# A change to a kernel

A Trainium2 kernel in raw Bass. Each change is traced through the code before it is run; then its result is given, and at the end why.

## The inputs

From the reference program:

~~~python
kernel_name = 'mk_adaln_ffn_d2_seqx_r8_0a114b'
~~~

The reference program's inputs, by name, type and shape:

~~~text
x: float32 [32, 32, 256]
cond_2048: float32 [32, 256]
L0_cond_b: float32 [256]
L0_ffn_attn_norm_w: float32 [256]
L0_ffn_q_w: float32 [2048, 256]
L0_ffn_k_w: float32 [512, 256]
L0_ffn_v_w: float32 [512, 256]
L0_ffn_o_w: float32 [256, 2048]
L0_ffn_q_norm_w: float32 [128]
L0_ffn_k_norm_w: float32 [128]
L0_ffn_ffn_norm_w: float32 [256]
L0_ffn_gate_w: float32 [8, 256]
L0_ffn_wg: float32 [8, 176, 256]
L0_ffn_wu: float32 [8, 176, 256]
L0_ffn_wd: float32 [8, 256, 176]
L1_cond_ada_w: float32 [256, 1536]
L1_cond_ada_b: float32 [1536]
L1_cond_qkv_w: float32 [256, 6144]
L1_cond_qkv_b: float32 [6144]
L1_cond_out_w: float32 [2048, 256]
L1_cond_out_b: float32 [256]
L1_cond_ffn_w1: float32 [256, 1024]
L1_cond_ffn_b1: float32 [1024]
L1_cond_ffn_w2: float32 [1024, 256]
L1_cond_ffn_b2: float32 [256]
L1_ffn_A: float32 [8, 64, 256]
L1_ffn_B: float32 [8, 256, 64]
L1_ffn_Wr: float32 [8, 256]
L1_ffn_br: float32 [8]
~~~

## The kernel

This version passes the check below. Parts that the changes do not touch are left out, as marked.

~~~python
from contextlib import ExitStack
import numpy as np
import concourse.bass as bass
from concourse import mybir
ALU = mybir.AluOpType
ACT = mybir.ActivationFunctionType
F32 = mybir.dt.float32
U32 = mybir.dt.uint32
F32R = mybir.dt.float32r
AX_X = mybir.AxisListType.X
P = 128
D = 256
DH = 128
DK = D // P
BATCH, SEQ = 32, 32
TOK = BATCH * SEQ
TILES = TOK // P
BT = P // SEQ
HQ, HKV = 16, 4
REP = HQ // HKV
BANK = 512
CHUNKS = TOK // BANK
CB = BANK // SEQ
CT = BANK // P
# ... lines 25 to 28 left out
MI = EI // P
GROUPS = HQ // 4
MLP = 4 * D
MM = MLP // P
RANK = 64
ER = NE * RANK
MR = ER // P
NADA = 6 * DK
# ... lines 37 to 41 left out
SS = 3
# ... lines 43 to 55 left out
def build_program(nc, x_tok, x_T, cond_T, cols, consts, rope_w, w_qkv0, w_o0, w_gate0, w_moe, w_ada,
                  w_attn1, w_ffn1, w_lora, w_r, out):
    with ExitStack() as ctx:
        def sb(name, shape, dt=F32):
            return ctx.enter_context(nc.sbuf_tensor(name, shape, dt))
        def sem(name):
            return ctx.enter_context(nc.semaphore(name))
# ... lines 63 to 68 left out
        ada = sb("ada", [P, NADA, BATCH])
        xT = sb("xT", [P, DK, TOK])
        yT = sb("yT", [P, DK, TOK])
# ... lines 72 to 78 left out
        strm_hi = sb("strm_hi", [P, SS, 4, P], F32R)
        strm_lo = sb("strm_lo", [P, SS, 4, P], F32R)
        raw_s = sb("raw_s", [P, SS * STREAM])
        work = sb("work", [P, 9728])
        bd = sb("bd", [P, 2, 16, BT, SEQ])
        pT = sb("pT", [P, HQ, SEQ])
        sm_s = sb("sm_s", [P, 16, SEQ])
        sm_e = sb("sm_e", [P, 16, SEQ])
# ... lines 87 to 100 left out
        ps = ctx.enter_context(nc.psum_tensor("ps", [P, 8, BANK], F32))
        comb_dram = nc.dram_tensor("comb_dram", [2, NE, TOK], F32, kind="Internal").ap()
        def c_(name, k=0, n=1):
            return col[:, COLS[name][0] + k:COLS[name][0] + k + n]
# ... lines 105 to 115 left out
        def carve(sizes):
            at, found = 0, []
# ... lines 118 to 124 left out
        PAIR = 2
# ... lines 126 to 143 left out
        qT1, kT1 = carve([4 * BANK, 4 * BANK])
        v1_ = work[:, 8 * BANK:16 * BANK]
        v1 = v1_.rearrange("p (r t n) -> p r t n", r=2, t=CT)
# ... lines 147 to 162 left out
        def flat(ap):
            return ap.rearrange("p a b -> p (a b)")
        def f32(ap):
            return ap.bitcast(F32)
        def batches(ap, n):
            return ap.rearrange("p (b l) -> p b l", b=n)
        def over(ap, n):
            return ap.unsqueeze(len(ap.shape)).broadcast_to([*ap.shape, n])
# ... lines 171 to 190 left out
        s_out1 = sem("out1")
# ... lines 192 to 202 left out
        s_piece_hi = sem("piece_hi")
        s_slice_hi = sem("slice_hi")
        s_squares = sem("squares")
        s_yrstd = sem("yrstd")
        s_s0_taken = sem("s0_taken")
# ... lines 208 to 214 stand in the diff
        s_ln2st = sem("ln2st")
        s_l2rstd = sem("l2rstd")
        s_xturn = sem("xturn")
        s_toep = sem("toep")
        s_y_act = sem("y_act")
# ... lines 220 to 242 left out
        s_xT1_copied = sem("xT1_copied")
        s_s1 = sem("s1")
        s_q1_copied = sem("q1_copied")
        s_pv1 = sem("pv1")
        s_pv1_hi = sem("pv1_hi")
        s_s1_shifted = sem("s1_shifted")
# ... lines 249 to 269 left out
        s_ada_ready = sem("ada_ready")
# ... lines 271 to 277 left out
        s_x1_ready = sem("x1_ready")
        s_z_ready = sem("z_ready")
        s_xn1_ready = sem("xn1_ready")
        s_pv1_lo = sem("pv1_lo")
# ... lines 282 to 286 left out
        s_bd1 = sem("bd1")
# ... lines 288 to 294 left out
        QK = NPROJ - 1
        ORDER = (QK - 1, *range(QK - 1), QK)
        QK_BANK = (2, 3, 0, 1, 2)
        Y_FIRST, Y_REST = slice(0, 2), slice(2, TILES)
        U = GROUPS * CHUNKS
# ... lines 300 to 303 left out
        HD = DH // 2
# ... lines 305 to 311 left out
        def parts_of(n, f):
# ... lines 313 to 315 left out
            return strm_hi[:, f % SS], strm_lo[:, f % SS]
        def conv_out(q, b, tiles):
            c, s = divmod(q, PAIR)
            rows = slice(SEQ * b, SEQ * (b + 1))
            src = ps[SEQ * q:SEQ * (q + 1), 4:8, :].rearrange("p e (i t b) -> p e i t b", i=SEQ // 2, b=BT)
            dst = hid[rows].rearrange("p t (e s i c) -> p s c e i t", e=4, s=PAIR, c=2)
            return dst[:, s, c, :, :, tiles], src[:, :, :, tiles, b]
# ... lines 323 to 328 stand in the diff
            return (s_out1, 4 * (u + 1)) if s == 3 else (s_proj1, 12 * u + 4 * (s + 1))
        @block.sync
        def _(sp):
            sp.dma_start(col[:], cols).then_inc(ld_cols, 16)
            sp.dma_start(cst[:], consts).then_inc(ld_consts, 16)
            sp.dma_start(xT[:], x_T).then_inc(ld_x, 16)
# ... lines 335 to 353 left out
            def spread(dst, layer, m, width, done_sem, s=slice(0, TOK)):
                lo, at = m * P, 0
                parts = []
                while at < P:
                    e = (lo + at) // width
                    n = min(P - at, (e + 1) * width - lo - at)
                    parts.append((e, at, n))
                    at += n
                if len(parts) == 1:
                    e, at, n = parts[0]
                    parts = [(e, 0, n // 2), (e, n // 2, n - n // 2)]
                for e, at, n in parts:
                    sp.dma_start(dst[at:at + n, :], comb_dram[layer, e:e + 1, s].broadcast_to([n, s.stop - s.start])).then_inc(done_sem, 16)
# ... lines 367 to 388 left out
            for f in range(SS, MM + MR - 1):
                sp.wait_ge(s_slice_lo, MI + f - SS + 1)
                src = w_ffn1[f] if f < MM else w_lora[f - MM]
                sp.dma_start(raw_t[:, f % SS, 0:2 * D], src).then_inc(ld_slice[f % SS], 16)
# ... lines 393 to 405 left out
        def _(pool):
            G = nc.gpsimd
            done = [0]
            def link(ins):
                done[0] += 1
                ins.then_inc(s_pool_chain, 1)
                pool.wait_ge(s_pool_chain, done[0])
            def inv_root(dst, src, n, scale, eps, done_sem):
                link(G.tensor_scalar(dst, src, scale, eps, ALU.mult, ALU.add))
                G.tensor_tensor(dst, dst, half[:, 0:n], ALU.pow).then_inc(done_sem, 1)
            def piece_lo(i, raw, slot):
                pool.wait_ge(s_piece_hi, i + 1)
                G.tensor_tensor(flat(w_lo[:, slot]), raw, flat(f32(w_hi[:, slot])),
                                ALU.subtract).then_inc(s_piece_lo, 1)
            def slice_lo(n, f, parts, last=True):
                pool.wait_ge(s_slice_hi, n + 1)
                hi, lo = parts_of(n, f)
                ins = G.tensor_tensor(flat(lo[:, 0:parts, :]), raw_t[:, f % SS, 0:parts * P],
                                      flat(f32(hi[:, 0:parts, :])), ALU.subtract)
                if last:
                    ins.then_inc(s_slice_lo, 1)
            link(G.memset(half[:], -0.5))
            pool.wait_ge(s_toep, BT)
            for i in range(NPROJ):
                piece_lo(i, raw0(i), i)
            def stats0(t):
# ... lines 432 to 435 left out
                for a, n in ((0, HKV), (HKV, HQ)):
# ... lines 437 to 440 left out
                    dst = nrt[:, t % 2, a:a + n]
                    link(G.tensor_scalar(dst, ssq[:, t % 2, a:a + n], r, r, ALU.mult, ALU.mult))
                    link(G.tensor_scalar(dst, dst, 1.0 / DH, 1e-6, ALU.mult, ALU.add))
                    link(G.tensor_tensor(dst, dst, half[:, 0:n], ALU.pow))
                    G.tensor_scalar(nrm[:, t % 2, a:a + n], dst, r, 1.0 if a == 0 else DH ** -0.5,
# ... lines 446 to 454 stand in the diff
            def moe_slice_lo(f):
                slice_lo(f, f, 4, last=False)
                G.tensor_tensor(down_lo[:, f % SS, :], raw_t[:, f % SS, 2 * D:3 * D], f32(down_hi[:, f % SS, :]),
                                ALU.subtract).then_inc(s_slice_lo, 1)
            for f in range(SS):
# ... lines 460 to 464 left out
            def mod_lo(n, t, src, done_sem):
                pool.wait_ge(s_mod_hi, n + 1)
                G.tensor_tensor(act_lo[:, :, t * P:(t + 1) * P], src.rearrange("p (m n) -> p m n", m=DK),
                                f32(act_hi[:, :, t * P:(t + 1) * P]), ALU.subtract).then_inc(done_sem, 1)
            for c in range(CHUNKS):
                for t in range(c * CT, (c + 1) * CT + 2):
# ... lines 471 to 473 left out
                    if t >= c * CT + 2:
                        mod_lo(t - 2, t - 2, mt[:, t % 2, :], s_xn1_ready)
# ... lines 476 to 493 left out
            G.tensor_tensor(flat(strm_lo[:, MM % SS, 2:4, :]), raw_t[:, 0, 2 * D:3 * D],
                            flat(f32(strm_hi[:, MM % SS, 2:4, :])), ALU.subtract).then_inc(s_slice_lo, 1)
# ... lines 496 to 498 left out
        def _(act):
            A = nc.scalar.activation
            squares = [0]
            def square(src, n, total):
                if squares[0] >= 3:
                    act.wait_ge(s_squares, squares[0] - 2)
                A(junk[:, squares[0] % 3, 0:n], src, ACT.Square, accum_out=total).then_inc(s_squares, 1)
                squares[0] += 1
            def piece_hi(i, raw_slot, slot):
                act.wait_ge(ld_piece[raw_slot], 16 * ((i - NPROJ) // RAWS + 2))
                A(flat(w_hi[:, slot]), raw_p[:, raw_slot, :], ACT.Copy).then_inc(s_piece_hi, 1)
            def slice_hi(n, f, parts, last=True):
                uses = f // SS + 1 if n < MI else (MI - 1 - f % SS) // SS + 1 + f // SS + 1
                act.wait_ge(ld_slice[f % SS], 16 * uses)
                ins = A(flat(parts_of(n, f)[0][:, 0:parts, :]), raw_t[:, f % SS, 0:parts * P], ACT.Copy)
                if last:
                    ins.then_inc(s_slice_hi, 1)
            def moe_slice_hi(f):
                slice_hi(f, f, 4, last=False)
                A(down_hi[:, f % SS, :], raw_t[:, f % SS, 2 * D:3 * D], ACT.Copy).then_inc(s_slice_hi, 1)
# ... lines 519 to 522 left out
            act.dma_start(shifts[SEQ * (BT - 1):P, 0:run - SEQ], flat_w(BT - 1, run - SEQ)).then_inc(ld_shifts, 16)
            edge_w = bass.AP(tensor=cols.tensor, offset=cols.offset + (P - 1) * NCOLS + COLS["convw"][0] + SEQ,
                             ap=[[1, SEQ], [1, SEQ]])
            act.dma_start(shifts[SEQ * (BT - 1):P, run - SEQ:run], edge_w).then_inc(ld_shifts, 16)
            def piece0_hi(i):
                act.wait_ge(ld_piece[i] if i < RAWS else ld_late[i - RAWS], 16)
                A(flat(w_hi[:, i]), raw0(i), ACT.Copy).then_inc(s_piece_hi, 1)
            def take_conv(tiles):
                for q in range(PAIR):
                    for b in range(BT):
                        A(*conv_out(q, b, tiles), ACT.Copy).then_inc(s_y_act, 1)
            def take_y(t):
                act.wait_ge(s_ytok_T, t + 1)
                for m in range(DK):
                    A(act_hi[:, m, t * P:(t + 1) * P], ps[:, Y_BANK, m * P:(m + 1) * P], ACT.Copy,
                      scale=c_("anw", m)).then_inc(s_yhi, 1)
            def square_y(t):
                square(hid[:, t, :], D, stat[:, t:t + 1])
            def exp0(t):
                act.wait_ge(s_s0_shifted, t + 1)
                A(sm_e[:], sm_s[:], ACT.Exp).then_inc(s_e0, 1)
            def take_proj(t, k):
                n = NPROJ * t + k
                act.wait_ge(s_proj0, n + 1)
                src = ps[:, k % 4, :]
                if k == NPROJ - 1:
# ... lines 549 to 551 left out
                    A(v0[:, t % 2, :], src, ACT.Copy, scale=stat[:, 8 + t:9 + t]).then_inc(s_v0_ready, 1)
# ... lines 553 to 557 left out
                A(raw[:, k, :], src, ACT.Copy).then_inc(s_raw_ready, 1)
                if k == 0 and t >= 1:
                    exp0(t - 1)
                at = 4 * k
                for h in range(4):
                    square(src[:, h * DH:(h + 1) * DH], DH, ssq[:, t % 2, at + h:at + h + 1])
            def take_qkT(t):
                if t >= 1:
                    act.wait_ge(s_s0, t)
                for k in range(QK):
                    f = QK * t + k
                    act.wait_ge(s_qkT_in_psum, f + 1)
                    A(qkT[:, k * BANK:(k + 1) * BANK], ps[:, QK_BANK[k], :], ACT.Copy).then_inc(s_qkT_copied, 1)
# ... lines 571 to 574 left out
            def take_pv0(t):
                if t >= 1:
                    act.wait_ge(s_o0_head, HQ * t)
                for b in range(BT):
                    act.wait_ge(s_pv0, BT * t + b + 1)
# ... lines 580 to 611 left out
            A(rt[:, 2], rt[:, 1], ACT.Exp).then_inc(s_gexp, 1)
            moe_slice_hi(1)
            moe_slice_hi(2)
            def hidden_hi(n):
# ... lines 616 to 618 left out
                A(hid_hi[:, n % 2, :], hm[:, n % 3, :], ACT.Copy).then_inc(s_hm_hi, 1)
            def gate(n):
# ... lines 621 to 623 left out
                A(sg[:, n % 2, :], ps[:, 4 + 2 * (n % 2), :], ACT.Silu).then_inc(s_sg_ready, 1)
# ... lines 625 to 627 left out
            for c in range(CHUNKS):
                A(cmbT[0:NE, c * BANK:(c + 1) * BANK], ps[0:NE, 2 + c, :], ACT.Copy).then_inc(s_combT_ready, 1)
# ... lines 630 to 642 left out
            def take_x1(t):
                act.wait_ge(s_zT, t + 1)
                src = ps[:, 6 + t % 2, 0:D].rearrange("p (m n) -> p m n", m=DK)
                A(xT[:, :, t * P:(t + 1) * P], src, ACT.Copy).then_inc(s_xT1_copied, 1)
            def mod_hi(n, t, src):
                act.wait_ge(s_mod, n + 1)
                A(act_hi[:, :, t * P:(t + 1) * P], src.rearrange("p (m n) -> p m n", m=DK),
                  ACT.Copy).then_inc(s_mod_hi, 1)
            def take_proj1(u):
                j = u // CHUNKS
                for k in range(12):
# ... lines 654 to 660 left out
                    src = ps[:, n % 2, :]
                    if k < 8:
                        if k == 0 and u >= 1:
                            act.wait_ge(s_s1, u)
                        dst, b = (qT1, "bq") if k < 4 else (kT1, "bk")
                        h = k % 4
                        A(dst[:, h * BANK:(h + 1) * BANK], src, ACT.Identity,
# ... lines 668 to 685 stand in the diff
            for t in range(CT + 1):
                if t < CT:
                    take_x1(t)
                if t >= 1:
                    mod_hi(t - 1, t - 1, mt[:, (t - 1) % 2, :])
            for u in range(U + 1):
                if u < U:
# ... lines 693 to 695 left out
                if u < U:
                    act.wait_ge(s_s1_shifted, u + 1)
                    A(sm_e[:], sm_s[:], ACT.Exp, scale=DH ** -0.5).then_inc(s_e1, 1)
# ... lines 699 to 701 left out
                if u < U:
# ... lines 703 to 707 left out
                if u == U - 1:
                    act.wait_ge(s_proj1, 12 * (U - 2))
                    act.wait_ge(s_out1, 4 * (U - 2))
                    for f in range(4):
                        slice_hi(MI + f, f, 4)
            for t in range(CT):
                act.wait_ge(s_x2T, t + 1)
                A(x2s[:, t, :], ps[:, 2 + t % 2, 0:D], ACT.Copy).then_inc(s_x2s_copied, 1)
            act.wait_ge(s_out1, 4 * U)
# ... lines 717 to 720 left out
            for t in range(CT, TILES):
                act.wait_ge(s_x2T, t + 1)
                A(x2s[:, t, :], ps[:, 2 + t % 2, 0:D], ACT.Copy).then_inc(s_x2s_copied, 1)
            for n, (m, c) in enumerate(FFN):
# ... lines 725 to 730 left out
                A(g32[:, n % 2, :], ps[:, 4 + n % 4, :], ACT.Gelu, bias=c_("b1", m)).then_inc(s_gelu, 1)
# ... lines 732 to 734 left out
                A(w_hi2[:, n % 4, :], g32[:, n % 2, :], ACT.Copy).then_inc(s_ghi, 1)
                if n in (4, 6):
                    slice_hi(MI + n // 2 + 4, n // 2 + 4, 4)
                if n == 8:
                    slice_hi(MI + MM, MM, 2)
                    act.wait_ge(ld_tail, 32)
                    A(flat(strm_hi[:, MM % SS, 2:4, :]), raw_t[:, 0, 2 * D:3 * D], ACT.Copy).then_inc(s_slice_hi, 1)
                if n in (10, 12):
                    slice_hi(MI + MM + n // 2 - 4, MM + n // 2 - 4, 2)
            def x4_hi(c):
                s = slice(c * BANK, (c + 1) * BANK)
                for m in range(DK):
                    act.wait_ge(s_x4_ready, DK * c + m + 1)
                    A(act_hi[:, m, s], xT[:, m, s], ACT.Copy).then_inc(s_x4_hi, 1)
            def router_exp(c):
                act.wait_ge(s_rsh, c + 1)
                A(rt[:, 2, c * CT:(c + 1) * CT], rt[:, 1, c * CT:(c + 1) * CT], ACT.Exp).then_inc(s_rexp, 1)
            def take_ups(first, end):
                for n in range(first, end):
                    act.wait_ge(s_lora_up, n + 1)
                    A(h1[:, n, :], ps[:, 4 + n % 4, :], ACT.Copy).then_inc(s_up_copied, 1)
            def take_selT(c):
                act.wait_ge(s_selT_psum, CT * (c + 1))
                A(selT[0:NE, c * BANK:(c + 1) * BANK], ps[0:NE, c, :], ACT.Copy).then_inc(s_selT_ready, 1)
# ... lines 759 to 768 left out
        def _(dve):
            done = [0]
            V = nc.vector
            def link(ins):
                done[0] += 1
                ins.then_inc(s_dve_chain, 1)
                dve.wait_ge(s_dve_chain, done[0])
# ... lines 776 to 782 left out
            for m in range(DK):
                for c in range(CHUNKS):
                    s = slice(c * BANK, (c + 1) * BANK)
                    V.transpose(yT[:, m, s], xT[:, m, s]).then_inc(s_xturn, 1)
            dve.wait_ge(ld_shifts, 16 * (BT + 1))
            every = "p i m l -> p (i m) l"
            for r in range(4):
                i = slice(r * SEQ // 4, (r + 1) * SEQ // 4)
                n = DK * SEQ // 4
                src = shifts.rearrange("p (i m l) -> p i m l", i=SEQ, m=DK)[:, i].rearrange(every)[:, :, ::-1]
                dst = toep[:, i].rearrange("p i m s l -> p (i m) s l")
# ... lines 794 to 799 left out
            def y_lo(t):
                dve.wait_ge(s_yhi, DK * (t + 1))
                s = slice(t * P, (t + 1) * P)
                for m in range(DK):
                    V.scalar_tensor_tensor(act_lo[:, m, s], ps[:, Y_BANK, m * P:(m + 1) * P], c_("anw", m),
                                           f32(act_hi[:, m, s]), ALU.mult, ALU.subtract).then_inc(s_ylo, 1)
# ... lines 806 to 816 left out
            def rope(t):
                for k in range(QK):
                    m = QK * t + k
                    at = (k + 1) % QK
                    dve.wait_ge(s_raw_ready, QK * t + at + 1)
                    src = raw[:, at, :]
# ... lines 823 to 825 left out
                    if k == QK - 1:
                        dve.wait_ge(s_nrm_ready, 2 * t + 1)
                        link(V.tensor_tensor(kn.rearrange("p (h d) -> p h d", h=4), src.rearrange("p (h d) -> p h d", h=4),
                                             over(nrm[:, t % 2, 0:HKV], DH), ALU.mult))
                        src = kn
                        i = 2
                    s4 = src.rearrange("p (h d) -> p h d", h=4)
# ... lines 833 to 835 left out
                    V.tensor_tensor(q4, s4, rep(tables[:, i, :], 4), ALU.mult)
                    link(V.tensor_tensor(r4.rearrange(halves, x=2), s4.rearrange(halves, x=2)[:, :, ::-1, :],
                                         rep(tables[:, i + 1, :], 4).rearrange(halves, x=2), ALU.mult))
                    V.tensor_tensor(q4, q4, r4, ALU.add).then_inc(s_roped, 1)
                    dve.wait_ge(s_roped, m + 1)
            def softmax_ratio(e_sem, e_count):
                dve.wait_ge(e_sem, e_count)
                link(V.tensor_reduce(sm_d[:], sm_e[:], AX_X, ALU.add))
                link(V.reciprocal(sm_r[:], sm_d[:]))
                link(V.tensor_tensor(sm_e[:], sm_e[:], over(sm_r[:], SEQ), ALU.mult))
            def softmax0_tail(t):
                softmax_ratio(s_e0, t + 1)
                if t >= 1:
                    dve.wait_ge(s_pv0, BT * t)
# ... lines 850 to 860 stand in the diff
                V.tensor_tensor(sm_s[:], ps[:, 4, :].rearrange("p (h k) -> p h k", h=HQ),
                                over(nrm[:, t % 2, HKV:HKV + HQ], SEQ), ALU.mult).then_inc(s_s0_taken, 1)
                dve.wait_ge(s_s0_taken, t + 1)
                link(V.tensor_reduce(sm_m[:], sm_s[:], AX_X, ALU.max))
                V.tensor_tensor(sm_s[:], sm_s[:], over(sm_m[:], SEQ), ALU.subtract).then_inc(s_s0_shifted, 1)
# ... lines 866 to 871 left out
            def to_h2(t):
                dve.wait_ge(s_hnT, t + 1)
                s = slice(t * P, (t + 1) * P)
                for m in range(DK):
                    V.tensor_scalar(h2[:, m, s], ps[:, t % 3, m * P:(m + 1) * P], c_("fnw", m), None,
# ... lines 877 to 879 left out
                V.tensor_tensor(act_lo[:, :, s], h2[:, :, s], f32(act_hi[:, :, s]), ALU.subtract).then_inc(s_h2_ready, 1)
            for s in range(TILES + 1):
                if s >= 1:
                    softmax0_head(s - 1)
                    if s == TILES:
                        for t in range(3):
                            norm_h(t)
                    softmax0_tail(s - 1)
                if s < TILES:
# ... lines 889 to 896 stand in the diff
                if s == TILES:
                    for t in range(TILES - 2):
                        to_h2(t)
                        if t + 3 < TILES - 1:
                            norm_h(t + 3)
                if s < TILES - 1:
                    y_lo(s + 1)
                if s >= 1:
                    dve.wait_ge(s_o0_head, HQ * s)
                    dve.wait_ge(s_squares, (4 * QK + 1) * (s - 1) + 1)
                    V.tensor_tensor(hid[:, s - 1, :], ps[:, 7, 0:D], hid[:, s - 1, :], ALU.add).then_inc(s_hid_attn, 1)
# ... lines 908 to 910 left out
            def shifted(logits, bias, g=slice(0, TILES)):
                src = logits
                if bias is not None:
                    link(V.tensor_tensor(rt[:, 0, g], logits, rep(bias, g.stop - g.start), ALU.add))
                    src = rt[:, 0, g]
                link(V.tensor_reduce(bst[:, g, 0], src, AX_X, ALU.max))
                return V.tensor_tensor(rt[:, 1, g], src, over(bst[:, g, 0], NE), ALU.subtract)
            def probs(g=slice(0, TILES)):
                link(V.tensor_reduce(bst[:, g, 1], rt[:, 2, g], AX_X, ALU.add))
                link(V.reciprocal(bst[:, g, 2], bst[:, g, 1]))
                link(V.tensor_tensor(rt[:, 3, g], rt[:, 2, g], over(bst[:, g, 2], NE), ALU.mult))
                for t in range(g.start, g.stop):
                    ins = V.max(rt[:, 4, t, :], rt[:, 3, t, :])
                link(ins)
                for t in range(g.start, g.stop):
                    ins = V.max_index(ridx[:, t, :], rt[:, 4, t, :], rt[:, 3, t, :])
                link(ins)
                link(V.tensor_copy(rt[:, 5, g], ridx[:, g]))
            def one_hot(dst, k, g=slice(0, TILES)):
# ... lines 930 to 942 left out
            V.tensor_tensor(rt[:, 9], rt[:, 7], rt[:, 8], ALU.add).then_inc(s_comb, 1)
            def weigh(n):
# ... lines 945 to 952 left out
                V.tensor_tensor(hid_lo[:, n % 2, :], hm[:, n % 3, :], f32(hid_hi[:, n % 2, :]),
                                ALU.subtract).then_inc(s_hm_ready, 1)
# ... lines 955 to 965 left out
            def residual1(a):
# ... lines 967 to 970 left out
                V.tensor_tensor(xres[:, t2, :], xres[:, t2, :], hid[:, t2, :], ALU.add).then_inc(s_x1_ready, 1)
            def ln_stats(src, t, done_sem):
                link(V.bn_stats(bst[:, t, 0:6], src))
                V.bn_aggr(bst[:, t, 6:8], bst[:, t, 0:6]).then_inc(done_sem, 1)
            def ln_apply(dst, src, t, r, done_sem):
                V.tensor_scalar(dst, src, bst[:, t, 6:7], stat[:, r + t:r + t + 1], ALU.subtract,
                                ALU.mult).then_inc(done_sem, 1)
            def modulate(src, n, t, dst, ring, scale, shift, done_sem):
                four = "p (m b l) -> p m b l"
                b4 = slice(BT * t, BT * (t + 1))
                m4 = dst.rearrange(four, m=DK, b=BT)
                if t >= ring:
                    dve.wait_ge(done_sem, t - ring + 1)
                link(V.tensor_tensor(m4, src.rearrange(four, m=DK, b=BT),
                                     over(ada[:, scale * DK:(scale + 1) * DK, b4], SEQ), ALU.mult))
                V.tensor_tensor(m4, m4, over(ada[:, shift * DK:(shift + 1) * DK, b4], SEQ), ALU.add).then_inc(s_mod, 1)
            def ln1(tiles):
                a = tiles[0]
                for t in range(a, a + CT + 2):
                    if t < a + CT:
                        if t % 2 == 0:
                            residual1(t // 2)
                        dve.wait_ge(s_x1_ready, t // 2 + 1)
# ... lines 994 to 998 left out
                        ln_apply(z[:, (t - 1) % 2, :], xres[:, t - 1, :], t - 1, 32, s_z_ready)
                    if t >= a + 2:
                        dve.wait_ge(s_zT, t - 1)
                        modulate(ps[:, 4 + t % 2, 0:D], t - 2, t - 2, mt[:, t % 2, :], 2, 1, 0, s_xn1_ready)
            ln1(range(0, CT))
# ... lines 1004 to 1018 stand in the diff
                for m in range(DK):
                    dst, src = yT[:, m, c * BANK:(c + 1) * BANK], ps[:, 6 + m, :]
                    if j == 0:
                        ins = V.tensor_copy(dst, src)
# ... lines 1023 to 1032 stand in the diff
                dve.wait_ge(s_xT1_copied, TILES)
                for m in ms:
                    gated(yT[:, m, c * BANK:(c + 1) * BANK], 2, "outb", c, m).then_inc(s_x2_ready, 1)
            def hidden_lo(n):
                dve.wait_ge(s_ghi, n + 1)
                V.tensor_tensor(w_lo2[:, n % 4, :], g32[:, n % 2, :], f32(w_hi2[:, n % 4, :]),
                                ALU.subtract).then_inc(s_glo, 1)
# ... lines 1040 to 1056 left out
            for u in range(U + 1):
                if u >= 1:
                    low_heads(u - 1, (0, 1))
                if u == U:
                    residual2(0, (0,))
                if u < U:
                    softmax1_head(u)
                if u >= 1:
                    low_heads(u - 1, (2,))
                if u == U:
                    residual2(0, (1,))
# ... lines 1068 to 1075 stand in the diff
                if u >= 1:
                    add_out(u - 1)
            residual2(1, range(DK))
            norm2(1)
            for n in range(2, NF):
                hidden_lo(n)
            def router1(c):
                g = slice(c * CT, (c + 1) * CT)
                dve.wait_ge(s_rlog, CT * (c + 1))
                shifted(ps[:, c, 0:CT * NE].rearrange("p (t e) -> p t e", t=CT), c_("br", 0, NE), g).then_inc(s_rsh, 1)
# ... lines 1086 to 1088 left out
                V.scalar_tensor_tensor(rt[:, 9, g], rt[:, 7, g], 1.0 / RANK, over(rt[:, 4, g, 0], NE), ALU.mult,
                                       ALU.mult).then_inc(s_wsel, 1)
            dve.wait_ge(s_x2_ready, DK * CHUNKS)
            for c in range(CHUNKS):
                s = slice(c * BANK, (c + 1) * BANK)
# ... lines 1094 to 1098 left out
                for m in range(DK):
                    dve.wait_ge(s_x4_hi, DK * c + m + 1)
                    V.tensor_tensor(act_lo[:, m, s], xT[:, m, s], f32(act_hi[:, m, s]),
                                    ALU.subtract).then_inc(s_x4_split, 1)
            router1(1)
            def add_lora(c):
                dve.wait_ge(s_hmk_used, MR * (c + 1))
                for a in range(c * CT // 2, (c + 1) * CT // 2):
                    t2 = slice(2 * a, 2 * a + 2)
                    V.tensor_tensor(xres[:, t2, :], ps[:, (a + 2) % 4, :].rearrange("p (b n) -> p b n", b=2),
                                    xres[:, t2, :], ALU.add).then_inc(s_y_ready, 1)
# ... lines 1110 to 1120 left out
        def _(pe):
            mm = nc.tensor.matmul
# ... lines 1123 to 1133 left out
            for m in range(DK):
                for g in range(PAIR):
                    for r in range(2):
                        at = r * BANK // 2
                        for q in range(2 * PAIR):
                            c, s = divmod(q, PAIR)
                            pick = ident.rearrange("p (g s i c) -> p g s c i", g=PAIR, s=PAIR, c=2)[:, g, s, c]
                            dst = ps[SEQ * q:SEQ * (q + 1), 4 + PAIR * m + g, at:at + BANK // 2]
# ... lines 1142 to 1144 left out
            for i in range(SEQ):
# ... lines 1146 to 1148 left out
                for m in range(DK):
                    for g in range(PAIR):
                        rows = slice(2 * SEQ * g, 2 * SEQ * (g + 1))
                        at = i // 2 * BATCH
# ... lines 1153 to 1156 left out
            def conv_taken(rounds):
                pe.wait_ge(s_y_act, PAIR * BT * rounds)
                pe.wait_ge(s_y_dve, PAIR * BT * rounds)
# ... lines 1160 to 1194 left out
            def scores0(t):
                if t == 0:
                    pe.wait_ge(s_ada_ready, 1)
                    pe.wait_ge(s_mask_ready, 2)
                if t >= 1:
                    pe.wait_ge(s_s0_taken, t)
                    pe.wait_ge(s_pv0_copied, BT * t)
# ... lines 1202 to 1211 left out
            def pv0(t):
# ... lines 1213 to 1216 left out
                for j in range(HKV):
                    for b in range(BT):
                        rows = slice(SEQ * b, SEQ * (b + 1))
# ... lines 1220 to 1225 left out
            def oproj(t):
                pe.wait_ge(s_pv0_copied, BT * (t + 1))
# ... lines 1228 to 1255 left out
            for s in range(TILES + 1):
                if s < TILES:
                    proj(s, range(NPROJ - 2 if s >= 1 else NPROJ))
                if s == 0:
# ... lines 1260 to 1265 left out
                    last.then_inc(s_ada_mm, 1)
# ... lines 1267 to 1292 left out
            def halves(slice_parts, part, s):
                hi, lo = slice_parts
# ... lines 1295 to 1332 left out
            def turn_z(t):
                pe.wait_ge(s_z_ready, t + 1)
                if t >= 2:
                    pe.wait_ge(s_mod, t - 1)
                    pe.wait_ge(s_xT1_copied, t - 1)
# ... lines 1338 to 1341 left out
                last.then_inc(s_zT, 1)
            def proj1(u):
                j, c = divmod(u, CHUNKS)
                s = slice(c * BANK, (c + 1) * BANK)
                pe.wait_ge(s_xn1_ready, CT * (c + 1))
# ... lines 1347 to 1357 stand in the diff
                        h = slice((k % 4) * DH, (k % 4 + 1) * DH)
                        terms = [(w_hi[:, w, m, h], w_lo[:, w, m, h], act_hi[:, m, s], act_lo[:, m, s]) for m in range(DK)]
                    else:
                        t = tokens(c * CT + k - 8)
# ... lines 1362 to 1388 stand in the diff
                i = 4 * (u // CHUNKS) + 3
                w = i % WSLOTS
                pe.wait_ge(s_pv1_lo, n + 1)
                if h == 0:
                    pe.wait_ge(s_piece_lo, NPROJ + i + 1)
                    if u >= 1:
                        pe.wait_ge(s_acc1, DK * u)
                for m in range(DK):
                    at = (h % 2) * D + m * P
                    last = split_mm(ps[:, 6 + m, :], [(w_hi[:, w, h // 2, at:at + P], w_lo[:, w, h // 2, at:at + P],
                                                       flat(strm_hi[:, n % SS]), flat(strm_lo[:, n % SS]))],
                                    start=(h == 0), stop=(h == 3))
                last.then_inc(s_out1, 1)
            def turn_x2(c):
                pe.wait_ge(s_x2_ready, DK * (c + 1))
                for t in range(c * CT, (c + 1) * CT):
                    if t >= 2:
                        pe.wait_ge(s_x2s_copied, t - 1)
                    if t in (4, 5):
                        pe.wait_ge(s_mod, TILES + t - 1)
                    for m in range(DK):
                        last = nc.tensor.transpose(ps[:, 2 + t % 2, m * P:(m + 1) * P], xT[:, m, tokens(t)], ident)
                    last.then_inc(s_x2T, 1)
# ... lines 1412 to 1427 left out
            pe.wait_ge(s_x1_ready, 1)
            for t in range(CT):
                keep_warm((14, 14, 6, 14)[t], 0)
                turn_z(t)
            keep_warm(16, 0)
            pe.wait_ge(s_x1_ready, 2)
# ... lines 1434 to 1461 stand in the diff
                keep_warm((4, 8, 8, 18)[t], 5)
            def ffn_up(n):
                m, c = FFN[n]
                s = slice(c * BANK, (c + 1) * BANK)
                if c == 0:
# ... lines 1467 to 1471 left out
            def ffn_down(n):
                m, c = FFN[n]
                pe.wait_ge(s_glo, n + 1)
                hi, lo = parts_of(MI + m, m)
                for d in range(DK):
                    last = split_mm(ps[:, 2 * c + d, :], [(hi[:, DK + d, :], lo[:, DK + d, :],
# ... lines 1478 to 1480 left out
            for n in range(NF + 2):
                if n == 3:
                    ffn_down(1)
                if n == 2:
                    pe.wait_ge(s_acc1, DK * U)
                if n < NF:
                    ffn_up(n)
                if n == 0:
                    keep_warm(14, 1)
                    turn_x2(1)
# ... lines 1491 to 1509 left out
            def lora_up(n):
# ... lines 1511 to 1518 left out
                f, part = (MM, DK) if m == MR - 1 else (MM + m, 0)
                split_mm(ps[:, 4 + n % 4, :], halves(parts_of(MI + f, f), part, s)).then_inc(s_lora_up, 1)
            def lora_down(n):
                m, c = LORA[n]
                pe.wait_ge(s_hmk_ready, n + 1)
                rows = raw_t[:, 1, 2 * D:3 * D] if m == MR - 1 else raw_t[:, (MM + m) % SS, D:2 * D]
# ... lines 1525 to 1555 left out
        np.tile(causal, (BT, 1)), np.tile(np.arange(NE), (P, 1))], axis=1).astype(np.float32)
def kernel(**inputs):
# ... lines 1558 to 1562 left out
    turn = np.roll(np.arange(DH), -(DH // 2))
# ... lines 1564 to 1604 left out
~~~

## The check

Each version is built for the chip and then run in the instruction-level simulator with its race detector on. The run must end, and the outputs must be finite and agree with the reference within bounds. A version can fail by a data race, a semaphore race, a deadlock, NaN or inf, wrong values, a read of memory that it has not written, or a refusal by the build. The simulator fills memory that was never written with NaN and refuses most reads of bytes that still belong to an earlier tile.

## Change 1, to the kernel above

~~~diff
--- before.py
+++ after.py
@@ -208,7 +208,6 @@
         s_roped = sem("roped")
         s_nrm_ready = sem("nrm_ready")
         s_ada_mm = sem("ada_mm")
-        s_bd_zero = sem("bd_zero")
         s_frstd = sem("frstd")
         s_lnst = sem("lnst")
         s_lrstd = sem("lrstd")
@@ -323,6 +322,12 @@
         def raw0(i):
             return raw_p[:, i, :] if i < RAWS else raw_x[:, i - RAWS, :]
         Y_BANK = 3
+        def heads_out(u, h):
+            n = 4 * u + h
+            at = (h // 2) * D
+            src = ps[:, 2 + 2 * (h % 2):4 + 2 * (h % 2), at:at + D]
+            hi, lo = (flat(w[:, n % SS]).rearrange("p (i n) -> p i n", i=2) for w in (strm_hi, strm_lo))
+            return src, hi, lo
         def piece_free(i):
             j, s = divmod(i - WSLOTS, 4)
             u = CHUNKS * j + CHUNKS - 1
@@ -446,9 +451,6 @@
                                     ALU.mult, ALU.mult).then_inc(s_nrm_ready, 1)
             for t in range(TILES):
                 stats0(t)
-                if t == 0:
-                    pool.wait_ge(s_ada_mm, 1)
-                    G.memset(bd[:], 0.0).then_inc(s_bd_zero, 1)
             for t, n in ((0, TILES - 1), (TILES - 1, 1)):
                 pool.wait_ge(s_squares, (4 * QK + 1) * TILES + t + n)
                 inv_root(stat[:, 24 + t:24 + t + n], stat[:, 16 + t:16 + t + n], n, 1.0 / D, 1e-6, s_frstd)
@@ -668,18 +670,18 @@
                           bias=c_(b, 4 * j + h)).then_inc(s_q1_copied, 1)
                     else:
                         if k == 8 and u >= 2:
-                            act.wait_ge(s_pv1, 4 * (u - 1))
+                            act.wait_ge(s_pv1, u - 1)
                         A(v1[:, u % 2, k - 8, :], src, ACT.Copy).then_inc(s_q1_copied, 1)
                 if u == 0:
                     mod_hi(TILES - 1, TILES - 1, mt[:, 1, :])
             def take_pv1(u, heads):
                 for h in heads:
                     n = 4 * u + h
-                    act.wait_ge(s_pv1, n + 1)
+                    act.wait_ge(s_pv1, u + 1)
                     if n >= SS:
                         act.wait_ge(s_out1, n - SS + 1)
-                    A(flat(strm_hi[:, n % SS]), ps[:, 4 + n % 2, :], ACT.Identity,
-                      bias=c_("bv", 4 * (u // CHUNKS) + h)).then_inc(s_pv1_hi, 1)
+                    src, hi, _ = heads_out(u, h)
+                    A(hi, src, ACT.Identity, bias=c_("bv", 4 * (u // CHUNKS) + h)).then_inc(s_pv1_hi, 1)
             act.wait_ge(s_hm_used, NM)
             for i in range(RAWS, WSLOTS):
                 piece_hi(NPROJ + i, i % RAWS, i)
@@ -850,11 +852,9 @@
                 V.transpose(flat(pT[:]), flat(sm_e[:])).then_inc(s_bd0, 1)
             def softmax1_tail(u):
                 softmax_ratio(s_e1, u + 1)
-                if u >= 2:
-                    dve.wait_ge(s_pv1, 4 * (u - 1))
-                for b in range(BT):
-                    rows = slice(SEQ * b, SEQ * (b + 1))
-                    V.transpose(bd[rows, u % 2, :, b, :], sm_e[rows]).then_inc(s_bd1, 1)
+                if u >= 1:
+                    dve.wait_ge(s_pv1, u)
+                V.transpose(flat(pT[:]), flat(sm_e[:])).then_inc(s_bd1, 1)
             def softmax0_head(t):
                 dve.wait_ge(s_nrm_ready, 2 * t + 2)
                 dve.wait_ge(s_s0, t + 1)
@@ -889,8 +889,14 @@
                     rope(s)
                 if s == 0:
                     dve.wait_ge(s_ada_mm, 1)
-                    V.tensor_tensor(ada[:], ps[:, 4, 0:NADA * BATCH].rearrange("p (n b) -> p n b", n=NADA),
-                                    over(c_("adab", 0, NADA), BATCH), ALU.add).then_inc(s_ada_ready, 1)
+                    link(V.tensor_tensor(ada[:], ps[:, 4, 0:NADA * BATCH].rearrange("p (n b) -> p n b", n=NADA),
+                                         over(c_("adab", 0, NADA), BATCH), ALU.add))
+                    for m in range(DK):
+                        n = 2 * DK + m
+                        src = ps[:, 4, n * BATCH:(n + 1) * BATCH].rearrange("p (c a i) -> p c i a", c=CHUNKS, i=2)
+                        dst = ada[:, n, :].rearrange("p (c i a) -> p c i a", c=CHUNKS, i=2)
+                        ins = V.tensor_scalar(dst, src, c_("adab", n), None, ALU.add)
+                    ins.then_inc(s_ada_ready, 1)
                     dve.wait_ge(s_ada_ready, 1)
                     for i in (DK, 4 * DK):
                         link(V.tensor_scalar(ada[:, i:i + DK, :], ada[:, i:i + DK, :], 1.0, None, ALU.add))
@@ -1004,15 +1010,16 @@
             ln1(range(CT, TILES))
             def softmax1_head(u):
                 dve.wait_ge(s_s1, u + 1)
-                s4 = ps[:, 2, :].rearrange("p (h k) -> p h k", h=16)
+                s4 = ps[:, 0, :].rearrange("p (h k) -> p h k", h=16)
                 link(V.tensor_reduce(sm_m[:], s4, AX_X, ALU.max))
                 V.tensor_tensor(sm_s[:], s4, over(sm_m[:], SEQ), ALU.subtract).then_inc(s_s1_shifted, 1)
             def low_heads(u, heads):
                 for h in heads:
                     n = 4 * u + h
                     dve.wait_ge(s_pv1_hi, n + 1)
-                    V.scalar_tensor_tensor(flat(strm_lo[:, n % SS]), ps[:, 4 + n % 2, :], c_("bv", 4 * (u // CHUNKS) + h),
-                                           flat(f32(strm_hi[:, n % SS])), ALU.add, ALU.subtract).then_inc(s_pv1_lo, 1)
+                    src, hi, lo = heads_out(u, h)
+                    V.scalar_tensor_tensor(lo, src, c_("bv", 4 * (u // CHUNKS) + h), f32(hi), ALU.add,
+                                           ALU.subtract).then_inc(s_pv1_lo, 1)
             def add_out(u):
                 j, c = divmod(u, CHUNKS)
                 dve.wait_ge(s_out1, 4 * (u + 1))
@@ -1023,10 +1030,15 @@
                     else:
                         ins = V.tensor_tensor(dst, src, dst, ALU.add)
                     ins.then_inc(s_acc1, 1)
+            def halved(ap):
+                return ap.rearrange("p (a i q) -> p i a q", i=2, q=SEQ)
             def gated(acc, gate, bias, c, m):
                 s = slice(c * BANK, (c + 1) * BANK)
                 link(V.scalar_tensor_tensor(batches(yT[:, m, s], CB), batches(acc, CB), c_(bias, m),
                                             over(ada[:, gate * DK + m, CB * c:CB * (c + 1)], SEQ), ALU.add, ALU.mult))
+                if gate == 2:
+                    part = yT[:, m, s].rearrange("p (i a q) -> p i a q", i=2, q=SEQ)
+                    return V.tensor_tensor(halved(xT[:, m, s]), halved(xT[:, m, s]), part, ALU.add)
                 return V.tensor_tensor(xT[:, m, s], xT[:, m, s], yT[:, m, s], ALU.add)
             def residual2(c, ms):
                 dve.wait_ge(s_acc1, DK * (U - CHUNKS + c + 1))
@@ -1068,8 +1080,6 @@
                 if u >= 1:
                     low_heads(u - 1, (3,))
                 if u < U:
-                    if u == 0:
-                        dve.wait_ge(s_bd_zero, 1)
                     softmax1_tail(u)
                 if u == U:
                     norm2(0)
@@ -1347,11 +1357,15 @@
                 for k in range(12):
                     if u == 0 and k in Z_BEHIND:
                         turn_z(CT + Z_BEHIND.index(k))
+                    if k == 11 and u >= 1:
+                        pv1(u - 1)
                     n = 12 * u + k
                     i = 4 * j + k // 4
                     w = i % WSLOTS
                     if k % 4 == 0:
                         pe.wait_ge(s_piece_lo, NPROJ + i + 1)
+                    if k == 0 and u >= 1:
+                        pe.wait_ge(s_s1_shifted, u)
                     if n >= 2:
                         pe.wait_ge(s_q1_copied, n - 1)
                     if k < 8:
@@ -1362,27 +1376,35 @@
                         terms = [(act_hi[:, m, t], act_lo[:, m, t], w_hi[:, w, m, :], w_lo[:, w, m, :]) for m in range(DK)]
                     split_mm(ps[:, n % 2, :], terms).then_inc(s_proj1, 1)
             def scores1(u):
-                pe.wait_ge(s_q1_copied, 12 * u + 8)
-                if u >= 1:
-                    pe.wait_ge(s_s1_shifted, u)
+                pe.wait_ge(s_q1_copied, 12 * u + 11)
                 for h in range(4):
                     for t in range(CT):
                         for b in range(BT):
                             q = h * BANK + t * P + b * SEQ
                             k = 4 * h + t
-                            last = mm(ps[b * SEQ:(b + 1) * SEQ, 2, k * SEQ:(k + 1) * SEQ], qT1[:, q:q + SEQ],
+                            last = mm(ps[b * SEQ:(b + 1) * SEQ, 0, k * SEQ:(k + 1) * SEQ], qT1[:, q:q + SEQ],
                                       kT1[:, q:q + SEQ], start=True, stop=True)
                 last.then_inc(s_s1, 1)
-            def pv1(u, h):
-                n = 4 * u + h
-                if h == 0:
-                    pe.wait_ge(s_q1_copied, 12 * (u + 1))
-                    pe.wait_ge(s_bd1, BT * (u + 1))
-                if n >= 2:
-                    pe.wait_ge(s_pv1_lo, n - 1)
-                for t in range(CT):
-                    last = mm(ps[:, 4 + n % 2, t * P:(t + 1) * P], v1[:, u % 2, t, h * DH:(h + 1) * DH],
-                              bd[:, u % 2, 4 * h + t].rearrange("p b q -> p (b q)"), start=True, stop=True)
+            def pv1(u):
+                if u == 0:
+                    pe.wait_ge(s_xn1_ready, TILES)
+                    pe.wait_ge(s_xT1_copied, TILES)
+                    pe.wait_ge(s_x1_ready, 4)
+                pe.wait_ge(s_q1_copied, 12 * (u + 1))
+                pe.wait_ge(s_bd1, u + 1)
+                if u >= 1:
+                    pe.wait_ge(s_pv1_lo, 4 * u)
+                for pair in range(2):
+                    for t in range(CT):
+                        for turn in range(2):
+                            for b in range(BT):
+                                odd_head = (b // 2 + turn) % 2
+                                h = 2 * pair + odd_head
+                                rows = slice(SEQ * b, SEQ * (b + 1))
+                                at = pair * D + t * 2 * SEQ + (b // 2) * SEQ
+                                last = mm(ps[:, 2 + 2 * odd_head + b % 2, at:at + SEQ],
+                                          v1[rows, u % 2, t, h * DH:(h + 1) * DH], pT[rows, 4 * h + t, :],
+                                          start=True, stop=True)
                 last.then_inc(s_pv1, 1)
             def out1(u, h):
                 n = 4 * u + h
@@ -1434,28 +1456,18 @@
             for u in range(U + 1):
                 if u < U:
                     proj1(u)
-                if u == 1:
-                    pe.wait_ge(s_xn1_ready, TILES)
-                    pe.wait_ge(s_xT1_copied, TILES)
                 if u == U:
                     keep_warm(22, 3)
-                if u >= 1:
-                    pv1(u - 1, 0)
-                    pv1(u - 1, 1)
+                    pv1(u - 1)
                 if u < U:
-                    if u == 0:
-                        pe.wait_ge(s_x1_ready, 4)
                     scores1(u)
                 if u >= 1:
-                    out1(u - 1, 0)
-                    pv1(u - 1, 2)
-                    out1(u - 1, 1)
-                    pv1(u - 1, 3)
-                    out1(u - 1, 2)
-                    if u == U:
-                        pe.wait_ge(s_s1_shifted, U)
-                        turn_x2(0)
-                    out1(u - 1, 3)
+                    for h in range(4):
+                        if u == U and h == 3:
+                            pe.wait_ge(s_s1_shifted, U)
+                            pe.wait_ge(s_pv1_lo, 4 * U)
+                            turn_x2(0)
+                        out1(u - 1, h)
             pe.wait_ge(s_q1_copied, 12 * U)
             for t in range(CT):
                 turn_z2((t,))
~~~

### Trace

1. The hunks in order.
- `s_bd_zero` is removed.
- New `heads_out(u, h)`: source `ps[:, 2+2*(h%2):4+2*(h%2), (h//2)*D : +D]`, destinations `strm_hi`/`strm_lo` slot `n % SS` viewed as [P, 2, 256].
- Pool: the `s_ada_mm` wait and the `bd` memset go.
- ACT: `s_pv1` counts change to one per u; `take_pv1` reads through `heads_out`.
- DVE: `softmax1_tail` makes one transpose into `pT`, one `s_bd1` increment per u.
- DVE: `ada` rows 4 and 5 are rewritten in permuted order.
- `softmax1_head` reads bank 0 instead of 2; `low_heads` uses `heads_out`.
- `gated` un-permutes for gate 2.
- The `s_bd_zero` wait goes.
- PE: `pv1(u-1)` moves inside `proj1(u)` at k = 11; a wait on `s_s1_shifted` at k = 0.
- `scores1` writes bank 0; `pv1(u)` becomes 32 row-tiled matmuls into banks 2 to 5.
- The PE main loop is reshaped; `turn_x2(0)` gains `s_pv1_lo >= 4*U`.

2. Removed waits. U = 4·2 = 8. Pool loses its wait on `s_ada_mm`, which guarded only the memset in the printed lines. `bd` loses its printed readers in `pv1`; lines 850 to 851 show layer 0 using `pT`. Other uses of `bd` would be in lines left out.

3. Bank 0, now shared by `proj1` (`n % 2`, even k) and the scores. Can `scores1(u)` overwrite an uncopied projection? The last even write is k = 10, n = 12u+10, and its copy brings `s_q1_copied` to 12u+11, exactly the new wait. Can `proj1(u+1)` k = 0 overwrite scores still being read? It waits `s_s1_shifted >= u+1`, raised by the subtract; the reduce before it is linked. ACT's next bank 0 read follows that projection. After u = 7, `pe.wait_ge(s_s1_shifted, U)` stands before `turn_x2(0)`. The scores matmuls use K = 128 and column tiles only.

4. Cycle test for `pv1(u-1)` at k = 11 of `proj1(u)`. It needs `s_q1_copied >= 12u`, already implied. It needs `s_bd1 >= u`, from `softmax1_tail(u-1)`, which needs `s_e1 >= u`; ACT issues that Exp in iteration u−1, before `take_proj1(u)`. It needs `s_pv1_lo >= 4(u-1)`, from `low_heads(u-2, ...)`, which DVE runs in iteration u−1. Head 3 needs `s_out1 >= 4(u-2)+1`, which PE issues in iteration u−1 after `scores1(u-1)`. DVE reaches the tail after these. `add_out(u-2)` follows the tail, so nothing circles. In ACT iteration u, `take_proj1(u)` runs through k = 11, which PE produces after `pv1(u-1)`; that needs nothing from ACT iteration u. The placement of `take_pv1` is in lines 693 to 707, left out. DVE's order puts heads 0, 1 before the softmax head and head 3 after, and head 3's `s_out1` need arrives after `scores1(u)`, as before.

5. u = 0 and 1. `pv1(0)` waits `s_xn1_ready >= 8`, `s_xT1_copied >= 8`, `s_x1_ready >= 4`. `proj1(1)` already needs `s_xn1_ready >= CT*2 = 8`. These close banks 4, 5 (`modulate` reads precede `s_mod`) and the residual reads that earlier held back the bank 2 scores. Does bank 0 in `scores1(0)` need `s_x1_ready >= 4`? `proj1(0)` wrote bank 0 before it without that wait, so the bank is already free. Which banks `residual1` reads is left out.

6. `pT` and `v1`. Tail(u) overwrites `pT` after `s_pv1 >= u`, meaning `pv1(u-1)` finished; the increment sits on the last matmul, and the Trainium skill page "TensorE: Matmul & The Clock Gate" states matmuls end in program order. For u = 0, layer 0's `pv0` reads lie far upstream through `s_e1`. `v1[:, u%2]` is rewritten at k = 8 after `s_pv1 >= u-1`, so `pv1(u-2)` is done. `sm_e` rewrite by Exp(u+1) follows `s_s1_shifted`, whose PE chain passes `pv1(u)`'s wait on `s_bd1 >= u+1` before `scores1(u+1)`. Closed.

7. Evacuation of banks 2 to 5. ACT reads h0 from banks 2–3, h1 from 4–5, h2 from 2–3, h3 from 4–5. DVE reads the same banks after `s_pv1_hi >= n+1`. Can ACT's h2 read overlap DVE's h0 read in banks 2–3? ACT's h2 (n = 4u+2) waits `s_out1 >= n-2 = 4u`, which is out1(u−1, 3), not out1(u, 0). DVE's h0 read is signalled by `s_pv1_lo >= 4u+1`, which ACT learns through `s_out1 >= 4u+1`. Before the change the same pair, n and n+2, shared bank `4 + n % 2`, but PE's `s_pv1_lo >= n-1` wait lay between them; that wait is gone. Likewise h3 waits `s_out1 >= 4u+1`, which orders it after DVE's h0 only, not DVE's h1 in banks 4–5. The Trainium skill page "PSUM — Partial Sum Buffer" says a ScalarE read with a VectorE read on one bank and quadrant collides even at disjoint columns.

8. Is another ordering present? DVE runs heads (0, 1), then `softmax1_head(u+1)`, then (2,). ACT has the Exp waiting `s_s1_shifted >= u+2` between the left-out blocks 693–695 and 699–701. If ACT takes heads 0, 1 before the Exp and 2, 3 after it, the wait on the subtract orders h2 and h3 behind DVE's h0 and h1, the reduce between being linked. The DVE order suits that split, but the lines are left out. For the last group (loop index U) the Exp is under `if u < U` and is skipped, so no such wait stands there: h2 of group 7 waits `s_pv1 >= 8` and `s_out1 >= 28` only, both met before DVE reads h0. ACT then issues h0, h1, h2 back to back, with DVE's h0 on banks 2–3 starting after h0's copy. On the printed lines nothing orders these two reads.

9. Row tiles in `pv1`. Bank = 2 + 2·odd_head + b%2. Turn 0: b = 0..3 gives banks 2, 3, 4, 5. Turn 1: odd_head = 1, 1, 0, 0 gives 4, 5, 2, 3. Bank 4 is written by row tile b = 2 and then, two matmuls later, by row tile b = 0, all 128 partitions, with no semaphore. The same PSUM page says different row tiles must not access one bank at once and that software must synchronise them. Start order does not exclude overlap, so this recurs on every trip from `pv1(0)`.

10. Values. Column at = pair·256 + t·64 + (b//2)·32 in bank i = b%2, so the free order is (i, a, q) with a = 2t + b//2, and batch 2a+i = 4t+b. `ada` dst (c, i, a) takes src (c, a, i); `halved` views `xT` as (a, i, q). These agree. The +1 at rows 2–3 and 8–9 misses rows 4–5. In `low_heads`, one PSUM tensor input with [P, 2, 256] operands is legal. `turn_x2(0)` writes banks 2, 3 after `s_pv1_lo >= 32`.

11. Weighing. Counts, cycles and layout close. Two bank conflicts remain: unsynchronised row tiles sharing banks 2 to 5 in `pv1(0)`, met first, and ACT against DVE reads at the last group, subject to left-out lines. The forecast is a data race of the PSUM bank kind.

Verdict before the run: it fails with a data race (chance of passing: 40 in 100).

### Result

The version failed with a data race.

~~~text
PsumBankConflict: PSUM bank conflict (core 0): PE WRITE(ps) and the earlier PE WRITE(ps) both use PSUM bank 4, partitions 0-31, and nothing orders them: the earlier instruction is PE instruction #2381 and engine PE is only synchronized with PE instructions through #2366. PSUM collision: two Tensor Engine matmuls from different row tiles (stationary operands at SBUF partitions 64 and 0, tiling mode 32x128) write the same PSUM bank quadrant (partitions 0-127 and 0-127) without ordering. The PE array runs different row tiles of one tiling mode concurrently; on trn2 this is NRT error 1004 (PSUM_COLLISION) at 4 or more fp32 columns per matmul and silently wrong sums at 1-2 columns.
Prior Instruction I-6255 :  PE Matmult out=[dt.float32@ps_set+2080:[[4096, 128], [1, 32]]] in=[dt.float32@pT_set+32896:[[512, 32], [1, 32]], dt.float32@work_set+626816:[[9728, 32], [1, 128]]] start_tensor_calc=True stop_tensor_calc=True tile_size=(32, 128) tile_position=(64, 0) 
Current Instruction I-6257 :  PE Matmult out=[dt.float32@ps_set+2048:[[4096, 128], [1, 32]]] in=[dt.float32@pT_set+128:[[512, 32], [1, 32]], dt.float32@work_set+4224:[[9728, 32], [1, 128]]] start_tensor_calc=True stop_tensor_calc=True tile_size=(32, 128) tile_position=(0, 0) 
  F
~~~

## Trying a fix

Step 9 found it: I-6255 is row tile 64 and I-6257 row tile 0, both in bank 4 of `pv1(0)`. A completion wait must separate the two `turn` values. Step 8's unordered reads of banks 2 to 5 in `take_pv1` need an `s_pv1_lo` wait too.

~~~diff
--- before.py
+++ after.py
@@ -209,4 +209,5 @@
         s_nrm_ready = sem("nrm_ready")
         s_ada_mm = sem("ada_mm")
+        s_pv1_turn = sem("pv1_turn")
         s_frstd = sem("frstd")
         s_lnst = sem("lnst")
@@ -679,4 +680,6 @@
                     n = 4 * u + h
                     act.wait_ge(s_pv1, u + 1)
+                    if h >= 2:
+                        act.wait_ge(s_pv1_lo, n - 1)
                     if n >= SS:
                         act.wait_ge(s_out1, n - SS + 1)
@@ -1395,7 +1398,10 @@
                 if u >= 1:
                     pe.wait_ge(s_pv1_lo, 4 * u)
-                for pair in range(2):
-                    for t in range(CT):
-                        for turn in range(2):
+                for turn in range(2):
+                    if turn == 1:
+                        last.then_inc(s_pv1_turn, 1)
+                        pe.wait_ge(s_pv1_turn, u + 1)
+                    for pair in range(2):
+                        for t in range(CT):
                             for b in range(BT):
                                 odd_head = (b // 2 + turn) % 2
~~~

With `turn` outermost, each of banks 2 to 5 has one row tile per half, and the wait on the sixteenth matmul's completion separates the halves. The next `pv1` starts behind `s_pv1_lo`. The new semaphore takes the place of `s_bd_zero`. In `take_pv1`, heads 2 and 3 wait only for DVE's heads 0 and 1, which precede them, so no cycle is visible. The risk is a hidden fault in left-out lines, such as `keep_warm(22, 3)` sharing bank 3. Chance of passing: 80 in 100.

The patched version passed the check.

The run confirms that both waits pass together on the simulator; the patched version was not run on a chip. It cures the row-tile fault and gives up overlap between the two `turn` halves. The forecast's "the sixteenth matmul's completion" is false: each half has 2·4·4 = 32 matmuls. The `take_pv1` wait, whose calls are left out, was not tested alone, and its need stays unproven.

## Why change 1 failed

The Trainium skill page "PSUM — Partial Sum Buffer" gives the rule: different row tiles may not write one bank and quadrant at once, and software must order them. Before the change `pv1` multiplied all 128 partitions of `v1` by `bd`, so it had one row tile.

A chip would be affected too: at 32 columns, overlapping writes raise error 1004.

The trace in hindsight. Step 9 decided it. Step 1 is false in "32 row-tiled matmuls": the loops give 2·4·2·4 = 64.

The result agrees with step 11's ranking: the row-tile conflict is met first. The ScalarE against VectorE overlap of steps 7 and 8 was not reached. The patched version's added `s_pv1_lo` wait covers those pairs (4u+1 for head 2, 4u+2 for head 3), but its pass does not show that the overlap was a fault.

Steps 2, 4 and 8 rested partly on left-out lines: other uses of `bd` and the placement of `take_pv1`. Step 5 guessed what the `s_x1_ready` wait protected.

To carry over. When a change makes matmuls use different row tiles, list for each, in issue order, the bank and quadrants that it writes and the partition at which its operands start. Check that a completion wait or an explicit drain stands wherever the same bank and quadrant pass from one row tile to another of one tiling mode.
